# A change to a kernel

A Trainium2 kernel in raw Bass. Each change is traced through the code before it is run; then its result is given, and at the end why.

## The inputs

From the reference program:

~~~python
kernel_name = 'mk_dlrm_tower_d1_rec_r8_303dd6'
~~~

The reference program's inputs, by name, type and shape:

~~~text
dense_ctx: float32 [1024, 16]
ids: int32 [1024, 32]
tbl_0: float32 [12500, 64]
tbl_1: float32 [125000, 64]
tbl_2: float32 [1000, 64]
tbl_3: float32 [12500, 64]
tbl_4: float32 [12500, 64]
tbl_5: float32 [125000, 64]
tbl_6: float32 [12500, 64]
tbl_7: float32 [125000, 64]
tbl_8: float32 [1000, 64]
tbl_9: float32 [1000, 64]
tbl_10: float32 [1000, 64]
tbl_11: float32 [1000, 64]
tbl_12: float32 [1250, 64]
tbl_13: float32 [1000, 64]
tbl_14: float32 [1250, 64]
tbl_15: float32 [12500, 64]
tbl_16: float32 [1250, 64]
tbl_17: float32 [1000, 64]
tbl_18: float32 [12500, 64]
tbl_19: float32 [1250, 64]
tbl_20: float32 [12500, 64]
tbl_21: float32 [12500, 64]
tbl_22: float32 [1250, 64]
tbl_23: float32 [1000, 64]
tbl_24: float32 [1250, 64]
tbl_25: float32 [1250, 64]
tbl_26: float32 [1000, 64]
tbl_27: float32 [1000, 64]
tbl_28: float32 [1000, 64]
tbl_29: float32 [1000, 64]
tbl_30: float32 [1000, 64]
tbl_31: float32 [1000, 64]
W_top1: float32 [512, 512]
b_top1: float32 [512]
W_top2: float32 [512, 256]
b_top2: float32 [256]
W_top3: float32 [256, 1]
L0_rec_kernel: float32 [64, 496, 64]
~~~

## The kernel

This version passes the check below.

~~~python
from contextlib import ExitStack
import numpy as np
import concourse.bass as bass
from concourse import mybir
F32 = mybir.dt.float32
F32R = mybir.dt.float32r
I32 = mybir.dt.int32
ALU = mybir.AluOpType
ACT = mybir.ActivationFunctionType
AX_X = mybir.AxisListType.X
P = 128
FIELDS = 32
EMBED = 64
BATCH = 1024
DENSE = 16
HID1, HID2 = 512, 256
TILES = BATCH // P
PAIRS = FIELDS * (FIELDS - 1) // 2
BANK = 8
FULL = 2 * BANK
GROUP = 4
GROUPS = FIELDS // GROUP
AHEAD = 3
DSLOTS = AHEAD + 1
CHUNK = FULL
CHUNKS = PAIRS // CHUNK
USLOTS = 3
PSLOTS = 4
KSLOTS = PSLOTS * FULL // CHUNK
TURNED_FIELDS = [18, 19, 21, 22, 23, 25, 26, 27, 28, 29, 30, 31]
LOW = FULL // 2
def pair(j, i):
    return j * (j - 1) // 2 + i
def plan_blocks():
    groups = []
    for g in range(GROUPS):
        blocks = []
        for j in range(GROUP * g, GROUP * g + GROUP):
            if j == 0:
                continue
            if j > FULL:
                n = BANK if j - BANK <= FULL and j not in TURNED_FIELDS else FULL
                blocks += [[(j, 0, n)], [(j, n, j - n)]]
            elif blocks and sum(n for _, _, n in blocks[-1]) + j <= FULL:
                blocks[-1].append((j, 0, j))
            else:
                blocks.append([(j, 0, j)])
        groups.append(blocks)
    return groups
GROUP_BLOCKS = plan_blocks()
BLOCKS = [b for g in GROUP_BLOCKS for b in g]
NB = len(BLOCKS)
FIRST = [sum(len(b) for b in GROUP_BLOCKS[:g]) for g in range(GROUPS + 1)]
WIDTH = [sum(n for _, _, n in b) for b in BLOCKS]
START = [sum(WIDTH[:k]) for k in range(NB + 1)]
TURNED = [b[0][0] in TURNED_FIELDS and b[0][1] == 0 for b in BLOCKS]
NT = sum(TURNED)
NS = NB - NT
T_INDEX = [sum(TURNED[:k]) for k in range(NB)]
S_INDEX = [k - T_INDEX[k] for k in range(NB)]
COLUMN = [sum(w for w, t in zip(WIDTH[:k], TURNED) if not t) for k in range(NB)]
STRAIGHT = PAIRS - NT * FULL
SHARES = [0.5] * 4 + [0.6] * 4
ON_ACT = [min(WIDTH[k] - 1, round(WIDTH[k] * SHARES[BLOCKS[k][-1][0] // GROUP])) for k in range(NB)]
SUMS = NT * FULL // 2
QUAD = 32
WHOLE = P // 2
HALF_ROWS = P // 2
assert NB % USLOTS == 0 and 2 * NB % PSLOTS == 0
assert SUMS == WHOLE + HALF_ROWS // 2 and STRAIGHT + DENSE == 2 * P + HALF_ROWS
def product_slot(u, k):
    return (u * NB + k) % PSLOTS
def sum_place(g):
    if g < WHOLE:
        return 3, QUAD * (g % 4), g // 4
    g -= WHOLE
    return 2, HALF_ROWS + QUAD * (g % 2), g // 2
def w1_rows():
    pairs = [(i, j) for k in range(NB) if not TURNED[k] for j, i0, n in BLOCKS[k] for i in range(i0, i0 + n)]
    rows = [i * (2 * FIELDS - i - 1) // 2 + j - i - 1 for i, j in pairs]
    rows += range(PAIRS, PAIRS + DENSE)
    rows += [None] * (HALF_ROWS + P)
    for k in range(NB):
        for i in range(FULL if TURNED[k] else 0):
            tile, quad, place = sum_place(T_INDEX[k] * LOW + i // 2)
            j = BLOCKS[k][0][0]
            rows[tile * P + quad + 2 * place + i % 2] = i * (2 * FIELDS - i - 1) // 2 + j - i - 1
    return rows
MLP_AT = {5: 0, 8: 1, 11: 2, 14: 3}
STEPS = 4
TURN_AT = [0, 5, 10, 15, 20, 26, 31, 36]
ROUND_AT = {k + 1: g for g, k in enumerate(TURN_AT)}
SPLIT_AT = {k + USLOTS: g for g, k in enumerate(TURN_AT)}
assert all(TURN_AT[g + 1] >= TURN_AT[g] + USLOTS + 2 for g in range(GROUPS - 1))
assert all(FIRST[g] <= TURN_AT[g] + USLOTS < NB for g in range(GROUPS))
EARLY_AT = {9: 0, 14: 1, 19: 2}
def build(nc, ids, tables, k_pairs, dense, w1, b1, w2, b2, w3, ident, pick, out):
    with ExitStack() as ctx:
        def sb(name, shape, dt=F32):
            return ctx.enter_context(nc.sbuf_tensor(name, shape, dt))
        def sem(name):
            return ctx.enter_context(nc.semaphore(name))
        k_split = sb("k_split", [P, PAIRS * EMBED], F32R)
        emb = [sb(f"emb{u}", [P, FIELDS * EMBED]) for u in range(2)]
        split_t = sb("split_t", [P, 2, GROUP // 2, 2, P], F32R)
        twice_t = sb("twice_t", [P, DSLOTS, GROUP // 2, 2, 2, P], F32R)
        low_t = [sb(f"low_t{u}", [P, LOW, P]) for u in range(2)]
        prod = sb("prod", [P, PSLOTS, FULL * EMBED])
        k_raw = prod[0:EMBED].rearrange("p s (c n) -> p (s c) n", n=CHUNK * EMBED)
        h0 = [sb(f"h0_{u}", [P, STRAIGHT + DENSE]) for u in range(2)]
        h0_t = sb("h0_t", [P, 4, P])
        h1_t = sb("h1_t", [P, 4, P])
        h2_t = sb("h2_t", [P, 2, P])
        y_row = sb("y_row", [1, P])
        w1_sb = sb("w1_sb", [P, 4, HID1])
        w2_sb = sb("w2_sb", [P, 4, HID2])
        w3_sb = sb("w3_sb", [P, 2])
        b1_sb = sb("b1_sb", [P, 4])
        b2_sb = sb("b2_sb", [P, 2])
        id_sb = sb("id_sb", [P, P])
        pick_sb = sb("pick_sb", [P, 62])
        ids_all = sb("ids_all", [P, TILES, FIELDS], I32)
        ids_now = [sb(f"ids_now{u}", [P, FIELDS], I32) for u in range(2)]
        u_ps = [ctx.enter_context(nc.psum_tensor(f"u_ps{s}", [P, FULL * EMBED], F32)) for s in range(USLOTS)]
        t_ps = ctx.enter_context(nc.psum_tensor("t_ps", [P, 512], F32))[:, 0:GROUP // 2 * P].rearrange(
            "p (m b) -> p m b", b=P)
        mlp_ps = ctx.enter_context(nc.psum_tensor("mlp_ps", [P, 4, P], F32))
        ids_loaded = sem("ids_loaded")
        ids_copied = sem("ids_copied")
        id_loaded = sem("id_loaded")
        weights_loaded = sem("weights_loaded")
        dense_loaded = [sem(f"dense_loaded{u}") for u in range(2)]
        gathered = [[sem(f"gathered{u}_{g}") for g in range(GROUPS)] for u in range(2)]
        k_loaded = [sem(f"k_loaded{s}") for s in range(KSLOTS)]
        k_hi_done = sem("k_hi_done")
        k_lo_done = sem("k_lo_done")
        transposed = sem("transposed")
        hi_done = sem("hi_done")
        lo_done = sem("lo_done")
        doubled = [sem(f"doubled{s}") for s in range(DSLOTS)]
        u_ready = sem("u_ready")
        multiplied = sem("multiplied")
        summed_v = sem("summed_v")
        summed_a = sem("summed_a")
        mlp_mm = sem("mlp_mm")
        mlp_out = sem("mlp_out")
        stored = sem("stored")
        block = ctx.enter_context(nc.Block())
        @block.gpsimd
        def _(pool):
            pool.wait_ge(ids_loaded, 16)
            copies_register = pool.alloc_register("copies")
            def tile(t, u):
                copies = t + 1
                if not isinstance(t, int):
                    pool.reg_mov(copies_register, t + 1)
                    copies = pool.snap(copies_register)
                nc.gpsimd.tensor_copy(ids_now[u][:], ids_all[:, t, :]).then_inc(ids_copied, 1)
                pool.wait_ge(ids_loaded, 16)
                pool.wait_ge(ids_copied, copies)
                for f in range(FIELDS):
                    nc.gpsimd.indirect_dma_start(
                        emb[u][:, f * EMBED:(f + 1) * EMBED], None, tables[f],
                        bass.IndirectOffsetOnAxis(ap=ids_now[u][:, f:f + 1], axis=0),
                    ).then_inc(gathered[u][f // GROUP], 16)
            tile(0, 0)
            tile(1, 1)
            with pool.Fori(1, TILES // 2) as it:
                for u in range(2):
                    t = 2 * it + u
                    pool.wait_ge(multiplied, (t - 1) * NB)
                    tile(t, u)
        @block.sync
        def _(sp):
            sp.dma_start(ids_all[:], ids.rearrange("(t p) f -> p t f", p=P)).then_inc(ids_loaded, 16)
            sp.dma_start(id_sb[:], ident).then_inc(id_loaded, 16)
            sp.dma_start(pick_sb[:], pick).then_inc(id_loaded, 16)
            def double(t, g):
                sp.wait_ge(lo_done, t * GROUPS + g + 1)
                for parity in range(2):
                    for half in range(2):
                        sp.dma_start(
                            twice_t[half * EMBED:(half + 1) * EMBED, g % DSLOTS, :, parity].bitcast(F32),
                            split_t[parity * EMBED:(parity + 1) * EMBED, g % 2].bitcast(F32),
                        ).then_inc(doubled[g % DSLOTS], 16)
            def load_dense(t, u):
                sp.dma_start(h0[u][:, STRAIGHT:], dense[bass.ts(t, P), :]).then_inc(dense_loaded[u], 16)
            def tile(t, u, last=False):
                for g in range(GROUPS):
                    if g + AHEAD < GROUPS:
                        double(t, g + AHEAD)
                    elif not last:
                        double(t + 1, g + AHEAD - GROUPS)
                    if g == 1:
                        load_dense(t, u)
            for c in range(CHUNKS):
                if c >= KSLOTS:
                    sp.wait_ge(k_lo_done, c - KSLOTS + 1)
                sp.dma_start(
                    k_raw[:, c % KSLOTS], k_pairs[:, c * CHUNK * EMBED:(c + 1) * CHUNK * EMBED],
                ).then_inc(k_loaded[c % KSLOTS], 16)
                if c - KSLOTS in EARLY_AT:
                    double(0, EARLY_AT[c - KSLOTS])
            sp.dma_start(w1_sb[:], w1.rearrange("(c p) n -> p c n", p=P)).then_inc(weights_loaded, 16)
            sp.dma_start(w2_sb[:], w2.rearrange("(c p) n -> p c n", p=P)).then_inc(weights_loaded, 16)
            sp.dma_start(w3_sb[:], w3).then_inc(weights_loaded, 16)
            sp.dma_start(b1_sb[:], b1).then_inc(weights_loaded, 16)
            sp.dma_start(b2_sb[:], b2).then_inc(weights_loaded, 16)
            tile(0, 0)
            with sp.Fori(1, TILES - 1, 2) as t1:
                for d in range(2):
                    tile(t1 + d, (1 + d) % 2)
            tile(TILES - 1, (TILES - 1) % 2, last=True)
            sp.wait_ge(stored, 16 * TILES)
        @block.scalar
        def _(act):
            act.sem_inc(mlp_out, 1)
            def round_k(c):
                act.wait_ge(k_loaded[c % KSLOTS], 16 * (c // KSLOTS + 1))
                nc.scalar.activation(
                    k_split[0:EMBED, c * CHUNK * EMBED:(c + 1) * CHUNK * EMBED], k_raw[:, c % KSLOTS], ACT.Copy,
                ).then_inc(k_hi_done, 1)
            def round_group(t, g, u, reused=True):
                act.wait_ge(transposed, t * GROUPS + g + 1)
                if reused:
                    before = g - 2 if g >= 2 else g - 2 + GROUPS
                    turn = (t if g >= 2 else t - 1) * (GROUPS // DSLOTS) + before // DSLOTS
                    act.wait_ge(doubled[before % DSLOTS], 64 * (turn + 1))
                if g < LOW // (GROUP // 2):
                    nc.scalar.activation(low_t[u][:, g * GROUP // 2:(g + 1) * GROUP // 2], t_ps, ACT.Copy)
                nc.scalar.activation(split_t[:, g % 2, :, 0], t_ps, ACT.Copy).then_inc(hi_done, 1)
            def sum_block(t, u, k):
                act.wait_ge(multiplied, t * NB + k + 1)
                for n in range(ON_ACT[k]):
                    product = prod[:, product_slot(u, k), n * EMBED:(n + 1) * EMBED]
                    last = nc.scalar.activation(product, product, ACT.Copy,
                                                accum_out=h0[u][:, COLUMN[k] + n:COLUMN[k] + n + 1])
                last.then_inc(summed_a, 1)
            def mlp_step(t, step):
                act.wait_ge(mlp_mm, STEPS * t + step + 1)
                if step == 0:
                    last = nc.scalar.activation(h0_t[:], mlp_ps[:], ACT.Copy)
                elif step == 1:
                    for m in range(4):
                        last = nc.scalar.activation(h1_t[:, m], mlp_ps[:, m], ACT.Relu, bias=b1_sb[:, m:m + 1])
                elif step == 2:
                    for m in range(2):
                        last = nc.scalar.activation(h2_t[:, m], mlp_ps[:, m], ACT.Relu, bias=b2_sb[:, m:m + 1])
                else:
                    act.wait_ge(stored, 16 * t)
                    last = nc.scalar.activation(y_row[:], mlp_ps[0:1, 0], ACT.Copy)
                last.then_inc(mlp_out, 1)
                if step == STEPS - 1:
                    act.wait_ge(mlp_out, STEPS * t + STEPS + 1)
                    act.dma_start(out[:, bass.ts(t, P)], y_row[:]).then_inc(stored, 16)
            def tile(t, u, first=False, last=False):
                for g in range(GROUPS):
                    for k in range(FIRST[g], FIRST[g + 1]):
                        if not first and k in MLP_AT:
                            mlp_step(t - 1, MLP_AT[k])
                        if k in ROUND_AT:
                            ahead = ROUND_AT[k] + AHEAD
                            if ahead < GROUPS:
                                round_group(t, ahead, u)
                            elif not last:
                                round_group(t + 1, ahead - GROUPS, 1 - u)
                        if not TURNED[k]:
                            sum_block(t, u, k)
            for c in range(CHUNKS):
                round_k(c)
                if c in EARLY_AT:
                    round_group(0, EARLY_AT[c], 0, reused=EARLY_AT[c] >= 2)
            tile(0, 0, first=True)
            act.wait_ge(weights_loaded, 80)
            with act.Fori(1, TILES - 1, 2) as t1:
                for d in range(2):
                    tile(t1 + d, (1 + d) % 2)
            tile(TILES - 1, (TILES - 1) % 2, last=True)
            for step in range(STEPS):
                mlp_step(TILES - 1, step)
        @block.vector
        def _(dve):
            def split_k(c):
                cols = slice(c * CHUNK * EMBED, (c + 1) * CHUNK * EMBED)
                dve.wait_ge(k_hi_done, c + 1)
                nc.vector.tensor_tensor(k_split[EMBED:P, cols], k_raw[:, c % KSLOTS],
                                        k_split[0:EMBED, cols].bitcast(F32), ALU.subtract).then_inc(k_lo_done, 1)
            def split_group(t, g):
                dve.wait_ge(hi_done, t * GROUPS + g + 1)
                nc.vector.tensor_tensor(split_t[:, g % 2, :, 1], t_ps,
                                        split_t[:, g % 2, :, 0].bitcast(F32), ALU.subtract).then_inc(lo_done, 1)
            def multiply(t, u, k):
                dve.wait_ge(u_ready, t * NB + k + 1)
                before, turn = (k - PSLOTS, t) if k >= PSLOTS else (k - PSLOTS + NB, t - 1)
                if not TURNED[before] and not (k < PSLOTS and isinstance(t, int) and t == 0):
                    dve.wait_ge(summed_a, turn * NS + S_INDEX[before] + 1)
                    dve.wait_ge(summed_v, turn * NS + S_INDEX[before] + 1)
                product = prod[:, product_slot(u, k)]
                if TURNED[k]:
                    last = nc.vector.tensor_tensor(product, u_ps[k % USLOTS][:],
                                                   low_t[u][:].rearrange("p m b -> p (m b)"), ALU.mult)
                at = 0
                for j, i, n in BLOCKS[k] if not TURNED[k] else ():
                    cols = slice(at * EMBED, (at + n) * EMBED)
                    last = nc.vector.tensor_tensor(product[:, cols], u_ps[k % USLOTS][:, cols],
                                                   emb[u][:, i * EMBED:(i + n) * EMBED], ALU.mult)
                    at += n
                last.then_inc(multiplied, 1)
            def sum_block(t, u, k):
                dve.wait_ge(multiplied, t * NB + k + 1)
                product = prod[:, product_slot(u, k), ON_ACT[k] * EMBED:WIDTH[k] * EMBED]
                nc.vector.tensor_reduce(h0[u][:, COLUMN[k] + ON_ACT[k]:COLUMN[k] + WIDTH[k]],
                                        product.rearrange("p (n e) -> p n e", e=EMBED), AX_X, ALU.add,
                                        ).then_inc(summed_v, 1)
            def tile(t, u, last=False):
                for g in range(GROUPS):
                    for k in range(FIRST[g], FIRST[g + 1]):
                        if k in SPLIT_AT:
                            ahead = SPLIT_AT[k] + AHEAD
                            if ahead < GROUPS:
                                split_group(t, ahead)
                            elif not last:
                                split_group(t + 1, ahead - GROUPS)
                        multiply(t, u, k)
                        if k > 0 and not TURNED[k - 1]:
                            sum_block(t, u, k - 1)
                if not TURNED[NB - 1]:
                    sum_block(t, u, NB - 1)
            for c in range(CHUNKS):
                split_k(c)
                if c in EARLY_AT:
                    split_group(0, EARLY_AT[c])
            dve.wait_ge(k_lo_done, CHUNKS)
            tile(0, 0)
            with dve.Fori(1, TILES - 1, 2) as t1:
                for d in range(2):
                    tile(t1 + d, (1 + d) % 2)
            tile(TILES - 1, (TILES - 1) % 2, last=True)
        @block.tensor
        def _(pe):
            def transpose_group(t, g, u):
                turn = (t // 2 if isinstance(t, int) else (t - u) // 2) + 1
                pe.wait_ge(gathered[u][g], 16 * GROUP * turn)
                if g > 0 or not isinstance(t, int) or t > 0:
                    pe.wait_ge(lo_done, t * GROUPS + g)
                for m in range(GROUP // 2):
                    f = GROUP * g + 2 * m
                    last = nc.tensor.transpose(t_ps[:, m], emb[u][:, f * EMBED:(f + 2) * EMBED], id_sb[:])
                last.then_inc(transposed, 1)
            def block_u(t, k):
                if k >= USLOTS or not isinstance(t, int) or t > 0:
                    pe.wait_ge(multiplied, t * NB + k + 1 - USLOTS)
                at = 0
                for j, i, n in BLOCKS[k]:
                    slot = j // GROUP % DSLOTS
                    if TURNED[k]:
                        for m in range(LOW):
                            for part in range(2):
                                last = nc.tensor.matmul(
                                    u_ps[k % USLOTS][:, m * P:(m + 1) * P],
                                    k_split[:, pair(j, 2 * m) * EMBED:pair(j, 2 * m + 2) * EMBED],
                                    twice_t[:, slot, j % GROUP // 2, j % 2, part],
                                    start=(part == 0), stop=(part == 1))
                        continue
                    done = 0
                    while done < n:
                        m = min(n - done, BANK - (at + done) % BANK)
                        dst = u_ps[k % USLOTS][:, (at + done) * EMBED:(at + done + m) * EMBED]
                        src = k_split[:, (pair(j, i) + done) * EMBED:(pair(j, i) + done + m) * EMBED]
                        for part in range(2):
                            last = nc.tensor.matmul(dst, twice_t[:, slot, j % GROUP // 2, j % 2, part], src,
                                                    start=(part == 0), stop=(part == 1))
                        done += m
                    at += n
                last.then_inc(u_ready, 1)
            def sum_turned(t, u, k):
                if T_INDEX[k] == 0:
                    pe.wait_ge(mlp_out, STEPS * t + 1)
                pe.wait_ge(multiplied, t * NB + k + 1)
                for m in range(LOW):
                    tile, quad, place = sum_place(T_INDEX[k] * LOW + m)
                    last = nc.tensor.matmul(mlp_ps[quad:quad + QUAD, tile],
                                            pick_sb[:, 30 - 2 * place:62 - 2 * place],
                                            prod[:, product_slot(u, k), m * P:(m + 1) * P],
                                            start=(place == 0), stop=(place == QUAD // 2 - 1))
            def mlp_step(t, u, step):
                if step > 0:
                    pe.wait_ge(mlp_out, STEPS * t + step + 1)
                if step == 0:
                    pe.wait_ge(summed_v, (t + 1) * NS)
                    pe.wait_ge(summed_a, (t + 1) * NS)
                    turn = (t // 2 if isinstance(t, int) else (t - u) // 2) + 1
                    pe.wait_ge(dense_loaded[u], 16 * turn)
                    for c in range(2):
                        nc.tensor.transpose(mlp_ps[:, c], h0[u][:, c * P:(c + 1) * P], id_sb[:])
                    last = nc.tensor.matmul(mlp_ps[0:HALF_ROWS, 2], h0[u][:, 2 * P:], id_sb[:], start=True, stop=True)
                elif step == 1:
                    for m in range(4):
                        for c in range(4):
                            last = nc.tensor.matmul(mlp_ps[:, m], w1_sb[:, c, m * P:(m + 1) * P], h0_t[:, c],
                                                    start=(c == 0), stop=(c == 3))
                elif step == 2:
                    for m in range(2):
                        for c in range(4):
                            last = nc.tensor.matmul(mlp_ps[:, m], w2_sb[:, c, m * P:(m + 1) * P], h1_t[:, c],
                                                    start=(c == 0), stop=(c == 3))
                else:
                    for c in range(2):
                        last = nc.tensor.matmul(mlp_ps[0:1, 0], w3_sb[:, c:c + 1], h2_t[:, c],
                                                start=(c == 0), stop=(c == 1))
                last.then_inc(mlp_mm, 1)
            def tile(t, u, first=False, last=False):
                for g in range(GROUPS):
                    for k in range(FIRST[g], FIRST[g + 1]):
                        if not first and k in MLP_AT:
                            mlp_step(t - 1, 1 - u, MLP_AT[k])
                        if k == FIRST[g]:
                            pe.wait_ge(doubled[g % DSLOTS], 64 * (t * (GROUPS // DSLOTS) + g // DSLOTS + 1))
                        block_u(t, k)
                        if k >= USLOTS and TURNED[k - USLOTS]:
                            sum_turned(t, u, k - USLOTS)
                        elif k < USLOTS and not first and TURNED[k - USLOTS + NB]:
                            sum_turned(t - 1, 1 - u, k - USLOTS + NB)
                        if k in TURN_AT:
                            ahead = TURN_AT.index(k) + AHEAD
                            if ahead < GROUPS:
                                transpose_group(t, ahead, u)
                            elif not last:
                                transpose_group(t + 1, ahead - GROUPS, 1 - u)
            pe.wait_ge(id_loaded, 32)
            for g in range(AHEAD):
                transpose_group(0, g, 0)
            pe.wait_ge(k_lo_done, CHUNKS)
            tile(0, 0, first=True)
            pe.wait_ge(weights_loaded, 80)
            with pe.Fori(1, TILES - 1, 2) as t1:
                for d in range(2):
                    tile(t1 + d, (1 + d) % 2)
            tile(TILES - 1, (TILES - 1) % 2, last=True)
            for k in range(NB - USLOTS, NB):
                if TURNED[k]:
                    sum_turned(TILES - 1, (TILES - 1) % 2, k)
            for step in range(STEPS):
                mlp_step(TILES - 1, (TILES - 1) % 2, step)
def by_partition(v):
    return np.ascontiguousarray(np.asarray(v).reshape(-1, P).T)
def kernel(**inputs):
    import concourse.bacc as bacc
    from concourse.bass_utils import run_bass_kernel_spmd
    order = [i * (2 * FIELDS - i - 1) // 2 + j - i - 1 for j in range(FIELDS) for i in range(j)]
    w1 = np.asarray(inputs["W_top1"])
    k = np.asarray(inputs["L0_rec_kernel"])
    pick = np.zeros((P, 62), np.float32)
    pick[:EMBED, 30] = 1
    pick[EMBED:, 31] = 1
    arrays = {
        "ids": np.asarray(inputs["ids"]),
        "k_pairs": np.ascontiguousarray(k[:, order, :]).reshape(EMBED, PAIRS * EMBED),
        "dense": np.asarray(inputs["dense_ctx"]),
        "w1": w1[w1_rows()],
        "b1": by_partition(inputs["b_top1"]),
        "w2": np.asarray(inputs["W_top2"]),
        "b2": by_partition(inputs["b_top2"]),
        "w3": by_partition(inputs["W_top3"]),
        "ident": np.eye(P, dtype=np.float32),
        "pick": pick,
    }
    for f in range(FIELDS):
        arrays[f"tbl_{f}"] = np.asarray(inputs[f"tbl_{f}"])
    nc = bacc.Bacc("TRN2", target_bir_lowering=False, num_devices=1)
    ap = {n: nc.dram_tensor(n, a.shape, mybir.dt.from_np(a.dtype), kind="ExternalInput").ap()
          for n, a in arrays.items()}
    out = nc.dram_tensor("out", (1, BATCH), F32, kind="ExternalOutput").ap()
    build(nc, ap["ids"], [ap[f"tbl_{f}"] for f in range(FIELDS)], ap["k_pairs"], ap["dense"],
          ap["w1"], ap["b1"], ap["w2"], ap["b2"], ap["w3"], ap["ident"], ap["pick"], out)
    r = run_bass_kernel_spmd(nc, [arrays], core_ids=[0])
    return r.results[0]["out"].reshape(BATCH, 1)
~~~

## The check

Each version is built for the chip and then run in the instruction-level simulator with its race detector on. The run must end, and the outputs must be finite and agree with the reference within bounds. A version can fail by a data race, a semaphore race, a deadlock, NaN or inf, wrong values, a read of memory that it has not written, or a refusal by the build. The simulator fills memory that was never written with NaN and refuses most reads of bytes that still belong to an earlier tile. The race detector takes semaphore waits and drains, with what follows from them, as order. Queue order serves between TensorE's matmuls and transposes, except in the row-tile case below; on another engine it does not order a compute instruction's write after an earlier compute instruction's read, whatever the distance. It also counts as data races, when nothing orders them, two engines on one PSUM bank and 32-partition quadrant, reads included; two matmuls from different row tiles of one tiling mode into one bank and quadrant; and two Pool instructions in which different Q7 cores both read or both write the same 16 partitions, the cores being counted from each operand's start partition. A wait on an engine's compute instruction covers its earlier compute instructions. Most reads of SBUF or PSUM bytes last written under another tensor's name are refused, padding included.

## Change 1, to the kernel above

~~~diff
--- before.py
+++ after.py
@@ -86,7 +86,8 @@
             j = BLOCKS[k][0][0]
             rows[tile * P + quad + 2 * place + i % 2] = i * (2 * FIELDS - i - 1) // 2 + j - i - 1
     return rows
-MLP_AT = {5: 0, 8: 1, 11: 2, 14: 3}
+MLP_PE_AT = {6: 0, 10: 1, 14: 2, 18: 3}
+MLP_ACT_AT = {5: 0, 9: 1, 13: 2, 17: 3}
 STEPS = 4
 TURN_AT = [0, 5, 10, 15, 20, 26, 31, 36]
 ROUND_AT = {k + 1: g for g, k in enumerate(TURN_AT)}
@@ -256,8 +257,8 @@
             def tile(t, u, first=False, last=False):
                 for g in range(GROUPS):
                     for k in range(FIRST[g], FIRST[g + 1]):
-                        if not first and k in MLP_AT:
-                            mlp_step(t - 1, MLP_AT[k])
+                        if not first and k in MLP_ACT_AT:
+                            mlp_step(t - 1, MLP_ACT_AT[k])
                         if k in ROUND_AT:
                             ahead = ROUND_AT[k] + AHEAD
                             if ahead < GROUPS:
@@ -412,8 +413,8 @@
             def tile(t, u, first=False, last=False):
                 for g in range(GROUPS):
                     for k in range(FIRST[g], FIRST[g + 1]):
-                        if not first and k in MLP_AT:
-                            mlp_step(t - 1, 1 - u, MLP_AT[k])
+                        if not first and k in MLP_PE_AT:
+                            mlp_step(t - 1, 1 - u, MLP_PE_AT[k])
                         if k == FIRST[g]:
                             pe.wait_ge(doubled[g % DSLOTS], 64 * (t * (GROUPS // DSLOTS) + g // DSLOTS + 1))
                         block_u(t, k)
~~~

### Trace

1. The hunks in order.
 - `MLP_AT` {5,8,11,14} becomes `MLP_PE_AT` {6,10,14,18} and `MLP_ACT_AT` {5,9,13,17}. These are block indices at which the four MLP steps of tile t-1 are issued.
 - ScalarE `tile` uses `MLP_ACT_AT`. It touches `mlp_ps` reads, `h0_t`, `h1_t`, `h2_t`, `y_row`, `mlp_mm` waits, and `mlp_out` and `stored` increments.
 - TensorE `tile` uses `MLP_PE_AT`. It touches `mlp_ps` writes, `mlp_out`, `summed_v`, `summed_a` and `dense_loaded` waits, and `mlp_mm` increments.
 - No shape or allocation changes, and no use of `MLP_AT` is left in either `tile`.

2. Block numbering from `plan_blocks`.
 - Group 0 is one block, 1+2+3=6.
 - Group 1 is [4,5,6] (15 columns) and [7], two blocks.
 - Groups 2 and 3 have four each.
 - Group 4 has j=16 as one block, then 17, 18 and 19 as two each, seven in all. Groups 5 to 7 have eight each.
 - `FIRST` = 0,1,3,7,11,18,26,34,42 and NB=42, which satisfies 42%3=0 and 84%4=0.
 - In group 4: k=11 is j=16, k=12,13 are j=17, k=14 is (18,0,16), k=15 is (18,16,2), k=16 is (19,0,16), k=17 is (19,16,3).
 - The first turned block is k=14, so `T_INDEX[14]` = 0.

3. Does step 0 still close at t=1? ScalarE before k=5 waits `mlp_mm` >= 1, having issued sums 0 to 4. TensorE reaches step 0 before block 6. By then `block_u(1,5)` needs `multiplied` for block 2, and the transpose at k=5 needs `lo_done` >= 12. That is group 3's split at VectorE k=3, fed by ScalarE's round at k=1. None needs ScalarE past k=4. Step 0's `summed_*` and `dense_loaded` waits concern tile 0 only. It closes, and `mlp_out` goes from 1 to 2.

4. Step 1: ScalarE before k=9 waits `mlp_mm` >= 2. TensorE reaches k=10 after `block_u(1,9)`, which needs multiply 6, which needs sums of block 2. TensorE also waits `mlp_out` >= 2, which is met. Its k=7 wait on `doubled[3]` rests on the split at VectorE k=3. ScalarE's round at k=6 takes the transpose issued at TensorE k=5. This closes; `mlp_out` becomes 3.

5. Step 2: ScalarE waits before k=13, TensorE issues before block 14. The k=10 transpose needs group 4's split at VectorE k=8, and its rounding at ScalarE k=6 precedes. The k=11 `doubled[0]` wait follows from that same split. Block 13 needs multiply 10, hence sums of block 6. `mlp_out` >= 3 is met, and it becomes 4.

6. Step 3: ScalarE waits before k=17 for `mlp_mm` >= 4. TensorE issues it before block 18. What lies on TensorE between blocks 14 and 18? At k=17, after `block_u`, the line `if k >= USLOTS and TURNED[k - USLOTS]: sum_turned(t, u, k - USLOTS)` has k-3 = 14, which is turned. So `sum_turned(1, 1, 14)` is called at k=17.

7. Inside it, `if T_INDEX[k] == 0: pe.wait_ge(mlp_out, STEPS * t + 1)` gives `mlp_out` >= 5. The increments so far are `act.sem_inc(mlp_out, 1)` plus steps 0, 1 and 2 of tile 0, total 4. The fifth comes only from ScalarE's step 3, which first waits `mlp_mm` >= 4. That `mlp_mm` increment is on TensorE's step 3, at k=18, behind the k=17 wait in TensorE's own stream. TensorE waits for ScalarE and ScalarE for TensorE.

8. Could another increment satisfy either wait? `mlp_out` is incremented only by the initial `sem_inc` and `mlp_step` on ScalarE; `mlp_mm` only by `mlp_step` on TensorE. Nothing else raises them. With the old table, step 3 was before block 14, ahead of the k=17 wait, so the cycle was absent.

9. Is tile 0 affected? There `first=True` skips the steps, and the k=17 wait is `mlp_out` >= 1, met by the initial increment. The first meeting is tile 1, in the first trip of the loop.

10. Does anything fail earlier, such as a race? `h0[0]` is read by step 0 in tile 1 while tile 1 writes `h0[1]`. The `mlp_ps` bank stays ordered by the `mlp_mm`/`mlp_out` alternation through step 2. `sum_turned` for late blocks of tile 0 runs at k=0 to 2, before step 0. The Trainium skill's bank × quadrant collision rule is met by those waits.

11. Forecast: tile 0 completes and tile 1 stops at k=17 with `mlp_out` at 4 against a wait for 5. The cycle is independent of timing, so a hang is expected on every schedule, ahead of any output.

Verdict before the run: it deadlocks (chance of passing: 2 in 100).

### Result

The version deadlocked.

~~~text
DeadlockException: Deadlock detected!
simulate(): machine quiescent with 7 timeline(s) still parked — deadlock:
  Core 0: ACT waits for PE, PE waits for ACT.
  The program has branches, so an instruction said to be still to come may never run.
  Core 0: ACT is stuck at I-1279 (RegisterAlu, just before kernel.py:252): mlp_mm (Sem139) is 3 and must be >= 4. PE I-3964 (Matmult, kernel.py:397) adds 1 on each pass of its loop, and PE is stuck in that loop at I-4122; 15 more instructions would add to it.
  Core 0: PE is stuck at I-4122 (EventSemaphore, just before kernel.py:383): mlp_out (Sem140) is 4 and must be >= 5. ACT I-1154 (Activation, kernel.py:243) adds 1 on each pass of its loop, and ACT is stuck in that loop at I-1279; 15 more instructions would add to it.
  Core 0: DVE is stuck at I-2558 (TensorTensor, kernel.py:306): u_ready (Sem135) is 60 and must be >= 61. PE I-3884 (Matmult, kernel.py:372) adds 1 on each pass of its loop, and PE is stuck in that loop at I-4122; 125 more instructions would add to it.
  Core 0: PL is stuck at I-5765 (FusedRegOps, just before kernel.py:159): multiplied (Sem136) is 60 and must be >= 84. DVE I-2366 (TensorTensor, kernel.py:306) adds 1 on each pass of its loop, and DVE is stuck in that loop at I-2558; 125 more instructions would add to it.
  Core 0: SP is stuck at I-657 (DMACopy, kernel.py:183): lo_done (Sem130) is 15 and must be >= 16. DVE I-2394 (TensorTensor, kernel.py:291) adds 1 on each pass of its loop, and DVE is stuck in that loop at I-2558; 20 more instructions would add to it.
~~~

## Trying a fix

Steps 6 and 7 found it: ACT's `mlp_mm` at 3 against 4 awaits PE's step 3 before block 18, behind PE's k=17 `sum_turned` wait, `mlp_out` at 4 against 5. DVE, PL and SP lag behind. The `18: 3` entry must move to 17, ahead of that wait.

~~~diff
--- before.py
+++ after.py
@@ -87,5 +87,5 @@
             rows[tile * P + quad + 2 * place + i % 2] = i * (2 * FIELDS - i - 1) // 2 + j - i - 1
     return rows
-MLP_PE_AT = {6: 0, 10: 1, 14: 2, 18: 3}
+MLP_PE_AT = {6: 0, 10: 1, 14: 2, 17: 3}
 MLP_ACT_AT = {5: 0, 9: 1, 13: 2, 17: 3}
 STEPS = 4
~~~

TensorE now issues step 3 before `block_u(t, 17)` and `sum_turned`, so ScalarE's wait before its k=17 is met and raises `mlp_out` to 5. Step 3 itself needs only ScalarE's step 2 at k=13; block 16 needs multiply 13, hence sums up to block 9. `mlp_ps` and `h0` keep their order through the same waits. The remaining risk is a fault in later tiles, whose blocks the first run never reached; it looks small. Chance of passing: 95 in 100.

The patched version passed the check.

The run confirms that the program now ends with right values and no race reported, under the simulator alone; the patched version was not run on a chip. It cures the fault and adds no order beyond need. It gives up one block of the last step's delay on TensorE. "must move to 17" is false as a must: by the code 15 or 16 would also stand ahead of the wait.

## Why change 1 failed

The rule that decides the case comes from the code: an engine runs its waits in program order, so a step that another engine must answer has to be issued before the wait for that answer. Before the change, both engines issued step 3 before block 14, ahead of the first `sum_turned`. A chip would hang as well (not run); the Trainium skill's page "Debugging Trainium Hangs" lists unsatisfiable semaphore waits as a cause.

The trace in hindsight. The forecast of a deadlock was right. Steps 6 and 7 decided it, and the patched version passes once that order alone is changed. Step 10 errs in "`sum_turned` for late blocks of tile 0 runs at k=0 to 2": of blocks 39, 40 and 41 only 40 (j=31, columns from 0) is turned, so it runs at k=1 alone. It touches nothing in the finding. The `u_ready` value of 60, which is 42+18, settles that the first 18 blocks of tile 1 were completed, as steps 6 and 11 had it; steps 3 to 5 argue only as far as block 13.

To carry over. When a change moves steps along an engine's stream, find every wait elsewhere in that stream that needs those steps' replies, such as the first `sum_turned` of the next tile, and check that the step is still issued before it.
